# A change to a kernel

A Trainium2 kernel in raw Bass. Each change is traced through the code before it is run; then its result is given, and at the end why.

## The inputs

From the reference program:

~~~python
kernel_name = 'mk_sandwich_d1_jaxref_r4_83e46d'
_drawn_inputs = setup_inputs
def setup_inputs(seed: int=0):
    np.random.seed(seed)
    _w = jnp.asarray
    def _L0_attn_setup():
        import jax, jax.numpy as jnp
        import numpy as np
        D_MODEL = 256
        NUM_HEADS = 16
        HEAD_DIM = D_MODEL // NUM_HEADS
        key = jax.random.key(seed)
        ks = jax.random.split(key, 5)
        B, S = (1, 1024)
        scale = 0.02
        return {'x': jax.random.normal(ks[0], (B, S, D_MODEL), dtype=jnp.float32), 'w_q': jax.random.normal(ks[1], (D_MODEL, D_MODEL), dtype=jnp.float32) * scale, 'w_k': jax.random.normal(ks[2], (D_MODEL, D_MODEL), dtype=jnp.float32) * scale, 'w_v': jax.random.normal(ks[3], (D_MODEL, D_MODEL), dtype=jnp.float32) * scale, 'w_o': jax.random.normal(ks[4], (D_MODEL, D_MODEL), dtype=jnp.float32) * scale}
    _L0_attn_in = _L0_attn_setup()
    def _L0_ffn_setup():
        import jax, jax.numpy as jnp
        import numpy as np
        DIM = 256
        def _reference_tuple_inner(x, W_r, W_k, W_v, mu_r, mu_k):
            B, T, C = x.shape
            x_prev = jnp.concatenate([jnp.zeros((B, 1, C), x.dtype), x[:, :-1, :]], axis=1)
            xr = mu_r * x + (1.0 - mu_r) * x_prev
            xk = mu_k * x + (1.0 - mu_k) * x_prev
            r = jax.nn.sigmoid(jnp.einsum('btc,dc->btd', xr, W_r))
            k = jnp.einsum('btc,dc->btd', xk, W_k)
            k_act = jnp.square(jax.nn.relu(k))
            out = r * jnp.einsum('btc,dc->btd', k_act, W_v)
            new_state = x[:, -1, :]
            return (out, new_state)
        key = jax.random.key(seed)
        ks = jax.random.split(key, 6)
        B, T, C = (8, 512, DIM)
        x = jax.random.normal(ks[0], (B, T, C), dtype=jnp.float32)
        s = 1.0 / np.sqrt(C)
        W_r = jax.random.uniform(ks[1], (C, C), jnp.float32, -s, s)
        W_k = jax.random.uniform(ks[2], (C, C), jnp.float32, -s, s)
        W_v = jax.random.uniform(ks[3], (C, C), jnp.float32, -s, s)
        mu_r = jax.random.uniform(ks[4], (C,), jnp.float32)
        mu_k = jax.random.uniform(ks[5], (C,), jnp.float32)
        return {'x': x, 'W_r': W_r, 'W_k': W_k, 'W_v': W_v, 'mu_r': mu_r, 'mu_k': mu_k}
    _L0_ffn_in = _L0_ffn_setup()
    _d = {'L0_attn_x': _L0_attn_in['x'], 'L0_attn_w_q': _L0_attn_in['w_q'], 'L0_attn_w_k': _L0_attn_in['w_k'], 'L0_attn_w_v': _L0_attn_in['w_v'], 'L0_attn_w_o': _L0_attn_in['w_o'], 'L0_ffn_W_r': _L0_ffn_in['W_r'], 'L0_ffn_W_k': _L0_ffn_in['W_k'], 'L0_ffn_W_v': _L0_ffn_in['W_v'], 'L0_ffn_mu_r': _L0_ffn_in['mu_r'], 'L0_ffn_mu_k': _L0_ffn_in['mu_k']}
    _x0 = _d['L0_attn_x']
    _d['L0_attn_x'] = jax.random.normal(jax.random.fold_in(jax.random.key(seed), 1), (8, 1024, 256), dtype=_x0.dtype)
    del _x0
    return _d
def setup_inputs(seed=0):
    import zlib
    import numpy as np
    out = dict(_drawn_inputs(seed))
    spreads = {}
    factors = {}
    for name, (base, spread) in spreads.items():
        noise = np.random.default_rng([zlib.crc32(name.encode()), seed]).standard_normal(out[name].shape)
        drawn = base * np.exp(spread * noise) if base else spread * noise
        out[name] = jnp.asarray(drawn.astype(out[name].dtype))
    for name, factor in factors.items():
        out[name] = (out[name] * factor).astype(out[name].dtype)
    return out
~~~

## The kernel

This version passes the check below. Parts that the changes do not touch are left out, as marked.

~~~python
from contextlib import ExitStack
import itertools
import concourse.bass as bass
import numpy as np
from concourse import mybir
F32 = mybir.dt.float32
F32R = mybir.dt.float32r
I32 = mybir.dt.int32
ALU = mybir.AluOpType
ACT = mybir.ActivationFunctionType
AX = mybir.AxisListType
B, S, D, H = 8, 1024, 256, 16
EPS = 1e-5
SCALE = 0.25
RANGE = 40.0
TERMS = ((0, 0), (0, 1), (1, 0))
Q_RUNS = ((0, 0, 2), (2, 1, 1))
K_RUNS = ((0, 0, 1), (1, 0, 2))
ROWS, SHIFT = 50, 48
W_NAMES = ("wq", "wk", "wv", "wo", "wkf", "wvf", "wr")
UNITS = 2 * B
STEPS = 32 * UNITS
PAIRED = 12
# ... lines 24 to 26 left out
EVEN = "V3 T0 y0 y1 Q00 K00 T1 z Q01 K01 k0 k1 r0 r1 v0 v1"
ODD = "Q10 K10 y0 y1 Q11 K11 V0 z V1 V2 k0 k1 r0 r1 v0 v1"
FIRST = {2: "V2", 3: "K01", 4: "V3", 5: "Q10", 6: "K10", 7: "K11", 8: "Q01", 9: "Q11", 12: "T0", 18: "T1", 20: "Q00",
         22: "K00", 24: "Q01", 26: "K01"}
NEXT_TO_LAST = {2: "V3", 4: "y0", 6: "y1", 14: "z", 20: "k0", 22: "k1", 24: "r0", 26: "r1", 28: "v0", 30: "v1"}
# ... lines 32 to 38 stand in the diff
FIRST_SPREADS = {2: [(1, (0, 1), (0,))], 6: [(1, (1,), (1,))], 7: [(2, (0, 1), (0,))], 8: [(2, (1,), (1,))],
                 10: [(3, (0, 1), (0,)), (3, (1,), (1,))], 16: [(qd, (0,), (1,)) for qd in range(4)]}
def owner(word, u):
    if word[0] in "TQK" or word in ("V0", "V1", "V2"):
# ... lines 43 to 45 left out
    word, n = piece
# ... lines 47 to 50 left out
    return dict(k1=(i + 2,), v0=(i + 1,), v1=(i + 2,), T00=(i + 1,), T10=(i + 1,)).get(word, ())
# ... lines 52 to 65 left out
    for i, (u, word) in begins.items():
        if word[0] in "Tz" and len(word) < 3:
            turns[i:i + 2] = [(word + str(c), owner(word, u)) for c in range(2)]
    for i, (u, word) in begins.items():
# ... lines 70 to 72 left out
        at = [i] if i < 9 else [i, i + 1]
# ... lines 74 to 79 left out
        for stage, j in enumerate(quad_at(g)):
# ... lines 81 to 90 left out
        for stage, j in enumerate(later_at(end[0][0], i) if end else ()):
# ... lines 92 to 94 left out
HALVES, TURNS, ENDS, RESTS = plan()
# ... lines 96 to 99 left out
def banks():
    of, freed = {}, {}
    free = [(4 + k, None) for k in range(3)]
    def take(user, banks_free):
        of[user], freed[user] = banks_free.pop(0)
    def left(piece):
        return of[piece], ("bank", piece)
    for word in ALONE:
# ... lines 108 to 110 left out
        for word in ALONE_IN.get(i, ()):
            take((word, 0), free)
            free.append(left((word, 0)))
        half = HALVES[i][0]
# ... lines 115 to 121 left out
    fifth, free = free[0], free[1:]
    at = {0: ("exp", PAIRED, 0), 1: ("exp", PAIRED, 1), 2: ("exp", PAIRED, 2), 3: ("exp", PAIRED, 3), 4: fifth[1]}
    number = [0, 1, 2, 3, fifth[0]]
    def take_for(i, j):
        k = HEAD_BANKS[i % 2][j]
        of[i, j], freed[i, j], at[k] = number[k], at[k], ("exp", i, j)
    for i in range(PAIRED, STEPS, 2):
# ... lines 129 to 134 left out
        elif HALVES[i][0]:
            take(HALVES[i][0][0], free)
        for user in ahead_heads(i):
# ... lines 138 to 151 stand in the diff
        return self
# ... lines 153 to 157 left out
        self.at, self.values, self.counting = {}, {}, True
    def up(self, sem, *names, by=1):
        value = self.values[sem.name] = self.values.get(sem.name, 0) + by
        for name in names:
            assert self.counting or self.at[name] == (sem, value), name
            self.at[name] = (sem, value)
        return sem, by
# ... lines 165 to 168 left out
        self.engine, self.events, self.passed = engine, events, {}
    def wait_ge(self, *names):
        highest = {}
        for name in names:
            sem, value = self.events.of(name)
            if sem is not None and value > highest.get(sem.name, (None, 0))[1]:
                highest[sem.name] = sem, value
        for key, (sem, value) in highest.items():
            if value > self.passed.get(key, 0):
                self.passed[key] = value
                self.engine.wait_ge(sem, value)
def sandwich_kernel(nc, x, wpack, consts, out):
    with ExitStack() as ctx:
        def sb(name, shape, dt=F32):
            return ctx.enter_context(nc.sbuf_tensor(name, shape, dt))
        def sem(name):
            return ctx.enter_context(nc.semaphore(name))
        WH = sb("WH", [128, 7, 2, 256], F32R)
        WL = sb("WL", [128, 7, 2, 256], F32R)
# ... lines 188 to 193 stand in the diff
        xB = [sb(f"xB{i}", [128, 4, 256]) for i in range(2)]
        xnT = [sb(f"xnT{i}", [128, 2, 1024], F32R) for i in range(2)]
        A = sb("A", [128, 1024])
        Bf = [sb(f"B{i}", [128, 1024], F32R) for i in range(2)]
        C = [sb(f"C{i}", [128, 1024], F32R) for i in range(2)]
        Z = sb("Z", [128, 2, 516])
        CC = sb("CC", [128, 2, 16, 32])
        On = sb("On", [128, 512])
        T = [sb(f"T{i}", [128, 512]) for i in range(2)]
        cT = [sb(f"cT{i}", [128, 1024], F32R) for i in range(2)]
        parts = [[sb(f"p{i}{j}", [128, 512])[:, :] for j in range(2)] for i in range(2)]
        parts.append([Z[:, :, :].rearrange("p a b -> p (a b)")[:, j * 512:j * 512 + 512] for j in range(2)])
        scratch = [sb(f"scratch{i}", [128, 512]) for i in range(3)]
        QS = [sb(f"QS{i}", [128, 2, 1024], F32R) for i in range(4)]
        KS = [sb(f"KS{i}", [128, 2, 1024], F32R) for i in range(4)]
        PT = [sb(f"PT{i}", [128, 4, 512]) for i in range(3)]
        V = [sb(f"V{i}", [128, 8, 16, 17]) for i in range(2)]
# ... lines 211 to 215 left out
        mvh = sb("mvh", [128, 4, 2])
        veh = sb("veh", [128, 4])
        rsh = sb("rsh", [128, 4])
        rec = sb("rec", [128, 16])
        gsm = sb("gsm", [128, 8])
        carry = sb("carry", [128, 2])
        flag = sb("flag", [1, 1], I32)
        mx = sb("mx", [128, 16])
        top_hi, top_lo = sb("top_hi", [16, 128]), mask[0:16, :]
        scr = nc.dram_tensor("scr", [2, 16, 2, 16, 1024], F32, kind="Internal").ap()
# ... lines 226 to 237 stand in the diff
        pieces = [(word, 0) for word in ALONE]
        for i in range(STEPS):
# ... lines 240 to 245 left out
        pe_wrote, act_wrote, dve_wrote, pool_wrote = (sem(f"{n}_wrote") for n in ("pe", "act", "dve", "pool"))
        consts_in, wide_in = sem("consts_in"), sem("wide_in")
        weights_in = [sem(f"weights_in{i}") for i in range(4)]
        xa_in = [sem(f"xa_in{i}") for i in range(2)]
        xb_in = [sem(f"xb_in{i}") for i in range(2)]
        out_stored = [sem(f"out_stored{i}") for i in range(2)]
# ... lines 252 to 257 stand in the diff
        up = events.up
        def wait_all(e, names):
            for name in names:
                e.wait_ge(*events.of(name))
        def weights_here(w):
            return "weights_in", W_NAMES.index(w) // 2
        def part_of(piece):
            def buffer(p):
                return "QK".index(p[0][0]) if p[1] else SENT.index(p[0]) % 3
            mine = [p for p in pieces if p[0][0] in "QK" and buffer(p) == buffer(piece)]
            at = mine.index(piece)
            return buffer(piece), mine[at - 1] if at else None
        def in_quad(b, qd, i, n):
# ... lines 271 to 276 stand in the diff
            kind, at = word[0], [int(d) for d in word[1:]]
            name = dict(Q="wq", K="wk", V="wv", y="wo", k="wkf", r="wr", v="wvf").get(kind)
            w = None if name is None else W_NAMES.index(name)
            src = dict(Q=xnT, K=xnT, V=xnT, D=xnT, E=xnT, y=cT, k=C, r=Bf, v=C)[kind]
# ... lines 281 to 302 left out
        def tensor(e):
# ... lines 304 to 340 left out
            def alone(piece):
                if piece[0][0] in "Tz":
                    turn(piece)
                    return
                operands_here(piece)
                if freed[piece]:
                    p.wait_ge(freed[piece])
                for cols, still, moving, start, stop in moving_of(*piece)(rows_of(2)):
                    ins = e.matmul(PM[bank[piece]][:, cols], still, moving, start=start, stop=stop,
                                   skip_group_check=True)
                ins.then_inc(*up(pe_wrote, ("piece", piece)))
# ... lines 352 to 432 left out
            def period(i):
# ... lines 434 to 446 left out
                if ahead:
# ... lines 448 to 451 left out
                    for one in ahead[1:3]:
                        score(*one)
# ... lines 454 to 461 stand in the diff
                for t in range(2):
# ... lines 463 to 484 left out
            for i in range(PAIRED):
# ... lines 486 to 492 left out
                scores(i + 1, 1)
# ... lines 494 to 505 stand in the diff
                if i >= STEPS:
                    return
                j, k, at = numbers[0], numbers[-1], bank[i, numbers[0]]
# ... lines 509 to 518 left out
            def first(word):
# ... lines 520 to 538 left out
                elif word[0] == "V":
                    g, = at
                    p.wait_ge(("V_ones",))
                    e.activation(V[0][:, 2 * g:2 * g + 2, :, 0:16], m[:, :].rearrange("p (t h r) -> p t h r", t=2, h=16),
                                 ACT.Copy).then_inc(*up(act_wrote, ("bank", piece), ("V", 0, g)))
                else:
                    u, _ = part_of(piece)
                    e.activation(parts[u][0].bitcast(F32R), m[:, :], ACT.Copy).then_inc(*up(act_wrote, ("hi", piece)))
# ... lines 547 to 558 stand in the diff
                p.wait_ge(("values", 8 * g + 7), ("On_turned", g - 1) if g else ("warm", 5))
# ... lines 560 to 563 left out
            def last_outputs(g):
                for h in range(2):
                    x_ = slice(256 * h, 256 * h + 256)
# ... lines 567 to 591 left out
            for i in range(PAIRED, STEPS, 2):
# ... lines 593 to 599 left out
                for (word, n), stage in ENDS[i + 1]:
                    if word[0] == "r":
                        sigmoids(n, int(word[1]))
# ... lines 603 to 640 stand in the diff
            def note(*names):
                return up(dve_wrote, *names)
            def quiet():
                return up(dve_wrote, ("dve", next(named)))
            def ln1_stats(b, g):
                ts = range(4 * g, 4 * g + 4)
# ... lines 647 to 657 left out
            def lower(dst, whole, hi, wait, *names):
                p.wait_ge(wait)
                e.tensor_tensor(dst, whole, hi, ALU.subtract).then_inc(*note(*names))
# ... lines 661 to 666 left out
                    e.tensor_scalar(place(w), place(w), 0.5, None, ALU.mult).then_inc(*note(("halved",)))
# ... lines 668 to 690 left out
            def norm_stats(what, u, g, src, *waits):
                for t in range(2):
                    p.wait_ge(*waits)
                    e.bn_stats(sth[:, 2 * g + t, :], src(t)).then_inc(*note((what, "stats", u, g, t)))
                for t in range(2):
                    p.wait_ge((what, "stats", u, g, t))
                    e.bn_aggr(mvh[:, 2 * g + t, :], sth[:, 2 * g + t, :]).then_inc(*note((what, "mean", u, g, t)))
            def normed(what, u, g, t, dst, src, *waits):
                n = 2 * g + t
                p.wait_ge((what, "r", u, g), *waits)
                e.tensor_scalar(dst, src, mvh[:, n, 0:1], rsh[:, n:n + 1], ALU.subtract, ALU.mult) \
                    .then_inc(*note((what, u, g, t)))
# ... lines 703 to 714 left out
                    e.tensor_copy(On[:, :], m[:, :]).then_inc(*note(("bank", piece)))
# ... lines 716 to 775 left out
            def last_quad():
# ... lines 777 to 782 left out
                def divided(h):
# ... lines 784 to 789 left out
                    e.tensor_tensor(CC[:, 1, y, 16:32], view[:, :, 0:16], over, ALU.mult) \
                        .then_inc(*note(("last_CC", h)))
# ... lines 792 to 819 stand in the diff
                        p.wait_ge(("off_taken", u - 1, g))
                    e.tensor_tensor(gsm[:, ts], mvh[:, ts, 0], rsh[:, ts], ALU.mult).then_inc(*note(("off", u, g)))
                    for t in range(2):
                        n = 2 * g + t
# ... lines 824 to 831 stand in the diff
                        normed("xn2", u, g, t, At[:, 2 * g + t, :], xB[hf][:, 2 * g + t, :], *a_free(u))
                    up(dve_wrote, ("xn2", u, g), by=0)
# ... lines 834 to 838 left out
            def mixed(u, c, dst, col, wait, name, *more):
                p.wait_ge(wait, *more)
                e.scalar_tensor_tensor(out=dst, in0=scratch[(1 + 4 * u + c) % 3][:, :], scalar=mu[:, col + c:col + c + 1],
                                       in1=Z[:, c, 0:512], op0=ALU.mult, op1=ALU.add).then_inc(*note(name))
            def after_z(piece, stage):
# ... lines 844 to 856 stand in the diff
                        e.memset(Z[:, c, 0:1], 0.0).then_inc(*note(("Z0", u, c)))
# ... lines 858 to 867 stand in the diff
                elif stage < 3:
                    c, both = stage - 1, slice((stage - 1) * 512, stage * 512)
# ... lines 870 to 874 left out
                    e.tensor_copy(C[0][:, both], A[:, both]).then_inc(*note(("xk_hi", u, c)))
# ... lines 876 to 880 left out
                    e.tensor_copy(Bf[0][:, both], diff).then_inc(*note(("xr_hi", u, c)))
                    lower(Bf[1][:, both], diff, Bf[0][:, both].bitcast(F32), ("xr_hi", u, c), ("xr", u, c),
                          ("lent", 1 + 4 * u + c))
            def last_mix(u):
                both = [slice(0, 512), slice(512, 1024)]
# ... lines 886 to 926 stand in the diff
                (word, u), g = piece, int(piece[0][1])
                for n in (2 * g, 2 * g + 1):
                    p.wait_ge(("xn2", u, g), ("off", u, g))
                    e.tensor_scalar(xB[u % 2][:, n, :], xB[u % 2][:, n, :], gsm[:, n:n + 1], None, ALU.subtract) \
# ... lines 931 to 940 stand in the diff
                    norm_stats("v", u, g, lambda t: At[:, 2 * g + t, :], ("product", u, g))
# ... lines 942 to 951 stand in the diff
            e.memset(On[:, :], 1.0).then_inc(*note(("On", "ones")))
            e.memset(V[0][:, :, :, 16:17], 1.0).then_inc(*quiet())
            e.memset(V[1][:, :, :, 16:17], 1.0).then_inc(*note(("V_ones",)))
# ... lines 955 to 994 left out
            for i in range(STEPS):
# ... lines 996 to 1010 left out
                if hf == 1 and s in LN1_AT and b + 2 < B:
# ... lines 1012 to 1028 stand in the diff
                ts = slice(2 * g, 2 * g + 2)
                p.wait_ge((what, "mean", u, g, 1))
                e.tensor_scalar(veh[:, ts], mvh[:, ts, 1], EPS, None, ALU.add).then_inc(*up(pool_wrote, (what, "v", u, g)))
                p.wait_ge((what, "v", u, g))
                e.tensor_tensor(rsh[:, ts], veh[:, ts], half[:, 0:2], ALU.pow) \
                    .then_inc(*up(pool_wrote, (what, "r", u, g)))
# ... lines 1035 to 1063 left out
                    e.tensor_tensor(r, r, r, ALU.mult).then_inc(*up(pool_wrote, ("square", n, t)))
# ... lines 1065 to 1079 left out
            for i in range(STEPS):
                u, s = i // 32, i % 32
                b, hf = u // 2, u % 2
                for piece, stage in ENDS[i] + RESTS[i]:
                    after(piece, stage)
                if u == 0 and s in (4, 6):
# ... lines 1086 to 1094 stand in the diff
            lately = {0: [], 1: []}
# ... lines 1096 to 1161 left out
            for i in range(STEPS):
# ... lines 1163 to 1171 left out
                for (word, n), stage in RESTS[i]:
                    if word == "v1" and stage == 1:
# ... lines 1174 to 1179 stand in the diff
                if b + 2 < B and (hf, s) == (0, 20):
# ... lines 1181 to 1194 left out
        for engine in (tensor, scalar, vector, gpsimd, sync):
            engine(Blank())
        events.counting, events.values = False, {}
# ... lines 1198 to 1203 left out
def kernel(**inputs):
# ... lines 1205 to 1208 left out
    def rows(a, order=_np.arange(256)):
# ... lines 1210 to 1218 left out
    wpack = _np.ascontiguousarray(_np.concatenate(packed + mus + wide, axis=1))
    consts = _np.concatenate([(p[:, None] == p[None, :]), (p[:, None] // 16 == p[None, :] // 16)],
                             axis=1).astype(_np.float32)
    arrays = {"x_dram": _np.ascontiguousarray(inputs["L0_attn_x"]), "w_dram": wpack, "c_dram": consts}
    nc = _bacc.Bacc("TRN2", target_bir_lowering=False, num_devices=1, dynamic_dma_scratch_size=256)
    args = [nc.dram_tensor(n, a.shape, _mybir.dt.from_np(a.dtype), kind="ExternalInput").ap()
# ... lines 1225 to 1229 left out
~~~

## The check

Each version is built for the chip and then run in the instruction-level simulator with its race detector on. The run must end, and the outputs must be finite and agree with the reference within bounds. A version can fail by a data race, a semaphore race, a deadlock, NaN or inf, wrong values, a read of memory that it has not written, or a refusal by the build. The simulator fills memory that was never written with NaN and refuses most reads of bytes that still belong to an earlier tile. The race detector takes semaphore waits and drains, with what follows from them, as order. Queue order serves between TensorE's matmuls and transposes, except in the row-tile case below; on another engine it does not order a compute instruction's write after an earlier compute instruction's read, whatever the distance. It also counts as data races, when nothing orders them, two engines on one PSUM bank and 32-partition quadrant, reads included; two matmuls from different row tiles of one tiling mode into one bank and quadrant; and two Pool instructions in which different Q7 cores both read or both write the same 16 partitions, the cores being counted from each operand's start partition. A wait on an engine's compute instruction covers its earlier compute instructions. Most reads of SBUF or PSUM bytes last written under another tensor's name are refused, padding included.

## Change 1, to the kernel above

~~~diff
--- before.py
+++ after.py
@@ -32,7 +32,7 @@
 LAST = {4: "y0", 6: "y1", 12: "z", 16: "k0", 18: "k1", 20: "r0", 22: "r1", 24: "v0", 26: "v1"}
 ALONE = ("T00", "T01", "D00", "E00", "T10", "D10", "T11", "E10", "V0", "E01", "E11")
 ALONE_IN = {0: ("V1", "Q00"), 1: ("K00",)}
-TAIL = ("y0", "y1", "z0", "z1", "k0", "k1", "r0", "r1", "v0", "v1")
+TAIL = ("y0", "z00", "z01", "k00", "k01", "r0", "v0", "y1", "z10", "z11", "k10", "k11", "r1", "v1")
 SENT = ("Q00", "K00", "K01", "Q10", "K10", "K11", "Q01", "Q11")
 LN1_AT = (3, 5, 26, 28)
 SPREAD_AT = (12, 18, 26)
@@ -138,14 +138,16 @@
             take_for(*user)
         if not TURNS[i]:
             free += [left(piece) for piece, _ in ENDS[i + 1]]
-    of[TAIL[0], UNITS - 1], freed[TAIL[0], UNITS - 1] = number[4], at[4]
-    for word in TAIL:
-        if word != TAIL[0]:
-            take((word, UNITS - 1), free)
-        if word == "z0":
-            free += [left((f"y{t}", UNITS - 1)) for t in range(2)]
-        if word[0] != "y":
-            free.append(left((word, UNITS - 1)))
+    u = UNITS - 1
+    of["y0", u], freed["y0", u] = number[4], at[4]
+    take(("y1", u), free)
+    for word, k in (("z00", 0), ("z01", 1), ("z10", 3)):
+        of[word, u], freed[word, u] = k, at[k]
+    take(("z11", u), free)
+    of["k01", u], freed["k01", u] = 2, at[2]
+    of["k11", u], freed["k11", u] = 7, ("last_On", 1)
+    for word, before in (("k00", "y0"), ("k10", "y1"), ("r0", "z00"), ("v0", "z01"), ("r1", "z10"), ("v1", "z11")):
+        of[word, u], freed[word, u] = left((before, u))
     return of, freed
 class Blank:
     def same(self, *args, **named):
@@ -188,6 +190,7 @@
         ident = sb("ident", [128, 128])
         mask = sb("mask", [128, 128])
         mu = sb("mu", [128, 4])
+        others = sb("others", [128, 4])
         ones = sb("ones", [128, 1])
         half = sb("half", [128, 8])
         xA = sb("xA", [128, 8, 256])
@@ -226,12 +229,14 @@
         PB = ctx.enter_context(nc.psum_tensor("M", [128, 7, 512], F32))
         PO = ctx.enter_context(nc.psum_tensor("O", [128, 512], F32))
         PS = [PB[:, 2 * i:2 * i + 2, :] for i in range(2)]
-        PM = [PB[:, k, :] for k in range(7)]
+        PM = [*(PB[:, k, :] for k in range(7)), PO[:, :]]
         At = A[:, :].rearrange("p (t c) -> p t c", t=4)
         xb_flat = [xB[i][:, :, :].rearrange("p t c -> p (t c)") for i in range(2)]
         wide = CC[:, :, :, :].rearrange("p m y r -> p (m y r)")
         idle = xA[:, 0:2, :].rearrange("p t c -> p (t c)")
         m0, m1 = PS[0][:, 0, 0:256], PS[0][:, 1, 0:256]
+        whole, acts, gates = (X[:, :, :].rearrange("p a b -> p (a b)") for X in (xA, PT[0], PT[1]))
+        mixes = V[0][:, :, :, :].rearrange("p t h r -> p (t h r)")[:, 0:2048]
         gram = scratch[0][:, 0:256]
         heads = [(b, qd, hf, kt) for b in range(B) for hf in range(2) for qd in range(4) for kt in range(8)]
         bank, freed = banks()
@@ -252,6 +257,7 @@
         quad_in = [sem(f"quad_in{i}") for i in range(4)]
         first_in = [sem(f"first_in{i}") for i in range(10)]
         rows_in, rows0_in = sem("rows_in"), sem("rows0_in")
+        whole_in = sem("whole_in")
         part_stored = [sem(f"part_stored{i}") for i in range(3)]
         top_pe, top_dve, top_sp = sem("top_pe"), sem("top_dve"), sem("top_sp")
         events = Events()
@@ -271,6 +277,12 @@
             if b == qd == 0 and not (i == 0 and n == 1):
                 return [("direct", i, p, n) for p in range(2)]
             return [("in_quad", b, qd, i, n)]
+        def whole_of(w, c, cols=slice(0, 256)):
+            at = 512 * (W_NAMES.index(w) - 3) + 256 * c
+            return whole[:, at + cols.start:at + cols.stop]
+        def group(buffer, second, g, c=None, t=None):
+            at = 1024 * second + 512 * g + (0 if c is None else 256 * c) + (0 if t is None else 128 * t)
+            return buffer[:, at:at + (512 if c is None else 256 if t is None else 128)]
         def rows_of(a):
             return slice(64 * a, 64 * a + 64) if a < 2 else slice(0, 128)
         def moving_of(word, n):
@@ -454,8 +466,78 @@
                 halves()
                 for one in ahead[3:5]:
                     score(*one)
+                if not ahead:
+                    tail_y_begins(0)
                 values(i)
                 values(i + 1)
+            u = UNITS - 1
+            def tail_y_begins(g):
+                piece, w = (f"y{g}", u), W_NAMES.index("wo")
+                p.wait_ge(("cT", u, 0, 0), ("cT", u, 0, 1), ("parted", "wo"))
+                if freed[piece]:
+                    p.wait_ge(freed[piece])
+                for t in range(2):
+                    tokens = slice((2 * g + t) * 128, (2 * g + t) * 128 + 128)
+                    for k, (i, j) in enumerate(TERMS):
+                        ins = e.matmul(PM[bank[piece]][:, 256 * t:256 * t + 256], cT[i][:, tokens], (WH, WL)[j][:, w, 0, :],
+                                       start=(k == 0), stop=False, skip_group_check=True)
+                ins.then_inc(*up(pe_wrote, ("half", piece)))
+            def tail_y(g):
+                piece = (f"y{g}", u)
+                p.wait_ge(("last_T", g), ("whole",))
+                for t in range(2):
+                    at = 256 * g + 128 * t
+                    ins = e.matmul(PM[bank[piece]][:, 256 * t:256 * t + 256], T[1][:, at:at + 128], whole_of("wo", 1),
+                                   start=False, stop=True, skip_group_check=True)
+                ins.then_inc(*up(pe_wrote, ("piece", piece)))
+            def tail_z(g):
+                for c in range(2):
+                    piece = (f"z{g}{c}", u)
+                    m = PM[bank[piece]]
+                    if freed[piece]:
+                        p.wait_ge(freed[piece])
+                    if g == 0:
+                        p.wait_ge(("carry", u - 1, c), ("consts",))
+                        e.matmul(m[:, 0:1], ident[:, :], carry[:, c:c + 1], start=True, stop=True) \
+                            .then_inc(*up(pe_wrote, ("before", u, g, c)))
+                    else:
+                        p.wait_ge(("xn2", u, 0, 1))
+                        e.matmul(m[:, 0:1], At[:, 1, c * 128:c * 128 + 128], ident[:, 127:128], start=True, stop=True) \
+                            .then_inc(*up(pe_wrote, ("before", u, g, c)))
+                for t in range(2):
+                    for c in range(2):
+                        piece = (f"z{g}{c}", u)
+                        p.wait_ge(("xn2", u, g, t))
+                        e.transpose(PM[bank[piece]][:, 1 + 128 * t:129 + 128 * t],
+                                    At[:, 2 * g + t, c * 128:c * 128 + 128], ident[:, :]) \
+                            .then_inc(*up(pe_wrote, *([("piece", piece)] if t else [("z_first", piece)])))
+            def tail_k(g):
+                for mt in range(2):
+                    piece = (f"k{g}{mt}", u)
+                    p.wait_ge(freed[piece])
+                    for c in range(2):
+                        p.wait_ge(("xk", u, g, c))
+                        e.matmul(PM[bank[piece]][:, 0:256],
+                                 whole_of("wkf", c, slice(128 * mt, 128 * mt + 128)), group(mixes, 0, g, c),
+                                 start=(c == 0), stop=(c == 1)) \
+                            .then_inc(*up(pe_wrote, ("piece" if c else "k_first", piece)))
+            def tail_gate(word, g):
+                piece = (f"{word}{g}", u)
+                p.wait_ge(freed[piece])
+                if word == "r":
+                    p.wait_ge(("xr", u, g, 0), ("xr", u, g, 1))
+                else:
+                    p.wait_ge(("kact", u, g, 0), ("kact", u, g, 1), ("halved", "whole"))
+                for t in range(2):
+                    for c in range(2):
+                        rows = group(mixes, 1, g, c, t) if word == "r" else group(acts, 0, g, c, t)
+                        ins = e.matmul(PM[bank[piece]][:, 256 * t:256 * t + 256], rows,
+                                       whole_of("wr" if word == "r" else "wvf", c), start=(c == 0), stop=(c == 1))
+                ins.then_inc(*up(pe_wrote, ("piece", piece)))
+            def fill(n):
+                for k in range(n):
+                    p.wait_ge(*[("exp", STEPS - n_, j) for n_ in (1, 2) for j in range(4)], ("xn", B - 1, 0))
+                    e.matmul(PS[1][:, 0, :], ident[:, :], idle, start=True, stop=True)
             warmed = itertools.count()
             warm(3)
             for n, m in ((0, m0), (1, m1)):
@@ -494,12 +576,21 @@
                 values(i)
             for i in range(PAIRED, STEPS, 2):
                 period(i)
-            for fillers, words in ((3, ("y0", "y1")), (8, ("z0", "z1")), (5, TAIL[4:])):
-                for k in range(fillers):
-                    p.wait_ge(*[("exp", STEPS - n, j) for n in (1, 2) for j in range(4)], ("xn", B - 1, 0))
-                    e.matmul(PS[1][:, 0, :], ident[:, :], idle, start=True, stop=True)
-                for word in words:
-                    alone((word, UNITS - 1))
+            tail_y_begins(1)
+            fill(2)
+            tail_y(0)
+            fill(1)
+            tail_y(1)
+            fill(8)
+            tail_z(0)
+            fill(1)
+            tail_k(0)
+            tail_z(1)
+            tail_gate("r", 0)
+            tail_k(1)
+            tail_gate("v", 0)
+            tail_gate("r", 1)
+            tail_gate("v", 1)
         def scalar(e):
             p = Program(e, events)
             def exponentials(i, *numbers):
@@ -547,12 +638,8 @@
             def sigmoids(u, g):
                 piece = (f"r{g}", u)
                 p.wait_ge(("piece", piece))
-                if u == UNITS - 1:
-                    p.wait_ge(("values", STEPS - 1))
-                    sg = PT[0][:, g, :]
-                else:
-                    p.wait_ge(("mixed", u, 0), ("mixed", u, 1), ("carry", u, 0), ("carry", u, 1))
-                    sg = Z[:, :, :].rearrange("p a b -> p (a b)")[:, g * 512:g * 512 + 512]
+                p.wait_ge(("mixed", u, 0), ("mixed", u, 1), ("carry", u, 0), ("carry", u, 1))
+                sg = Z[:, :, :].rearrange("p a b -> p (a b)")[:, g * 512:g * 512 + 512]
                 e.activation(sg, PM[bank[piece]][:, :], ACT.Tanh, scale=0.5) \
                     .then_inc(*up(act_wrote, ("bank", piece), ("sig", u, g)))
             def outputs(g):
@@ -603,38 +690,39 @@
                 exponentials(i + 2, 2, 3)
                 exponentials(i + 3, 1)
             last_outputs(STEPS // 8 - 1)
-            u, tail = UNITS - 1, UNITS * 8
-            for h in range(2):
-                to = slice(512 + 256 * h, 768 + 256 * h)
-                p.wait_ge(("last_T", h), ("piece", ("y1", u - 1)))
-                e.activation(cT[0][:, to], T[1][:, 256 * h:256 * h + 256], ACT.Copy) \
-                    .then_inc(*up(act_wrote, ("last_cT_hi", h)))
-            for c in range(2):
-                piece = (f"z{c}", u)
-                p.wait_ge(("piece", piece), ("product", u - 1, 1))
-                e.activation(Z[:, c, 1:513], PM[bank[piece]][:, :], ACT.Copy) \
-                    .then_inc(*up(act_wrote, ("bank", piece), ("Z", u, c)))
-            for t in range(2):
-                cols = slice(512 * t, 512 * t + 512)
-                p.wait_ge(("sum_k", u, t), ("piece", ("v1", u - 1)))
-                e.activation(C[0][:, cols], A[:, cols], ACT.Copy).then_inc(*up(act_wrote, ("xk_hi", u, t)))
-            for t in range(2):
-                cols = slice(512 * t, 512 * t + 512)
-                p.wait_ge(("mixed", u, t), ("piece", ("r1", u - 1)))
-                e.activation(Bf[0][:, cols], scratch[(1 + 4 * u + t) % 3][:, :], ACT.Copy) \
-                    .then_inc(*up(act_wrote, ("xr_hi", u, t)))
-            for t in range(2):
-                piece, n = (f"k{t}", u), 1 + 4 * u + 2 + t
-                p.wait_ge(("piece", piece), ("lent", n - 3))
-                e.activation(scratch[n % 3][:, :], PM[bank[piece]][:, :], ACT.Relu) \
-                    .then_inc(*up(act_wrote, ("bank", piece), ("relu", u, t)))
-            for t in range(2):
-                cols = slice(512 * t, 512 * t + 512)
-                p.wait_ge(("square", u, t), ("piece", ("k1", u)))
-                e.activation(C[0][:, cols], scratch[(1 + 4 * u + 2 + t) % 3][:, :], ACT.Copy) \
-                    .then_inc(*up(act_wrote, ("kact_hi", u, t)))
-            for g in range(2):
-                sigmoids(u, g)
+            u = UNITS - 1
+            def scaled(name, col, g):
+                for c in range(2):
+                    piece = (f"z{g}{c}", u)
+                    p.wait_ge(("piece", piece), ("consts",), *([("xk", u, g, c)] if name == "r" else []))
+                    e.activation(group(mixes, name == "r", g, c), PM[bank[piece]][:, 1:257], ACT.Identity,
+                                 scale=mu[:, col + c:col + c + 1]).then_inc(*up(act_wrote, ("scaled", name, g, c)))
+            def tail_sigmoids(g):
+                piece = (f"r{g}", u)
+                p.wait_ge(("piece", piece))
+                e.activation(group(gates, 0, g), PM[bank[piece]][:, :], ACT.Tanh, scale=-0.5) \
+                    .then_inc(*up(act_wrote, ("sig", u, g)))
+            def centred(g):
+                for t in range(2):
+                    n = 2 * g + t
+                    p.wait_ge(("v", "mean", u, g, t))
+                    e.activation(group(gates, 1, g, t), group(acts, 1, g, t), ACT.Identity, scale=-1.0, bias=mvh[:, n, 0:1]) \
+                        .then_inc(*up(act_wrote, ("centred", g, t)))
+            def tail_relu(g):
+                for mt in range(2):
+                    p.wait_ge(("piece", (f"k{g}{mt}", u)))
+                    e.activation(group(acts, 0, g, mt), PM[bank[f"k{g}{mt}", u]][:, 0:256], ACT.Relu) \
+                        .then_inc(*up(act_wrote, ("relu", u, g, mt)))
+            scaled("k", 2, 0)
+            scaled("r", 0, 0)
+            tail_relu(0)
+            scaled("k", 2, 1)
+            scaled("r", 0, 1)
+            tail_relu(1)
+            tail_sigmoids(0)
+            centred(0)
+            tail_sigmoids(1)
+            centred(1)
         def vector(e):
             p = Program(e, events)
             named = itertools.count()
@@ -792,28 +880,21 @@
                     p.wait_ge(("last_CC", h))
                     e.transpose(at[:, x_], CC[:, 1, y, :].rearrange("p y r -> p (y r)")) \
                         .then_inc(*note(("last_T", h)))
-                def rest(h):
-                    x_, to = slice(256 * h, 256 * h + 256), slice(512 + 256 * h, 768 + 256 * h)
-                    lower(cT[1][:, to], at[:, x_], cT[0][:, to].bitcast(F32), ("last_cT_hi", h), ("cT", UNITS - 1, 1, h))
                 turned(0)
                 divided(0)
                 turned(1)
-                rest(0)
                 divided(1)
-                rest(1)
             def a_free(u):
                 return [("added", u - 1, 1)] if u else []
             def after_y(piece, stage):
                 (word, u), g = piece, int(piece[0][1])
-                hf, m, ts = u % 2, PM[bank[piece]], slice(2 * g, 2 * g + 2)
-                copy, here = A[:, 512 * g:512 * g + 512], ("piece", piece)
-                if stage == 0 and u < UNITS - 1:
+                hf, ts = u % 2, slice(2 * g, 2 * g + 2)
+                m = A[:, 512 * g:512 * g + 512]
+                if stage == 0:
                     p.wait_ge(("piece", piece), *a_free(u))
-                    e.tensor_copy(copy, m[:, :]).then_inc(*note(("bank", piece)))
-                if u < UNITS - 1:
-                    m, here = copy, ("bank", piece)
+                    e.tensor_copy(m, PM[bank[piece]][:, :]).then_inc(*note(("bank", piece)))
                 if stage == 0:
-                    norm_stats("y", u, g, lambda t: m[:, t * 256:t * 256 + 256], here)
+                    norm_stats("y", u, g, lambda t: m[:, t * 256:t * 256 + 256], ("bank", piece))
                 elif stage == 1:
                     p.wait_ge(("y", "r", u, g), ("y", "mean", u, g, 1))
                     if u:
@@ -824,8 +905,7 @@
                         p.wait_ge(("y", "r", u, g), ("xB", u), ("off", u, g))
                         e.scalar_tensor_tensor(out=xB[hf][:, n, :], in0=m[:, t * 256:t * 256 + 256],
                                                scalar=rsh[:, n:n + 1], in1=xB[hf][:, n, :], op0=ALU.mult, op1=ALU.add) \
-                            .then_inc(*note(*([("bank", piece)] if t and u == UNITS - 1 else []),
-                                            *([("with_y", u, g)] if t else [("with_y_first", u, g)])))
+                            .then_inc(*note(("with_y", u, g) if t else ("with_y_first", u, g)))
                     norm_stats("xn2", u, g, lambda t: xB[hf][:, 2 * g + t, :], ("with_y", u, g))
                 else:
                     for t in range(2):
@@ -844,13 +924,12 @@
                 (word, u), c = piece, int(piece[0][1])
                 m = PM[bank[piece]]
                 if stage == 0:
-                    if u < UNITS - 1:
-                        p.wait_ge(("piece", piece))
-                        if u:
-                            p.wait_ge(("product", u - 1, 1))
-                        else:
-                            p.wait_ge(*[("stored", (w, 0)) for w in SENT if SENT.index(w) % 3 == 2][-1:])
-                        e.tensor_copy(Z[:, c, 1:513], m[:, :]).then_inc(*note(("bank", piece), ("Z", u, c)))
+                    p.wait_ge(("piece", piece))
+                    if u:
+                        p.wait_ge(("product", u - 1, 1))
+                    else:
+                        p.wait_ge(*[("stored", (w, 0)) for w in SENT if SENT.index(w) % 3 == 2][-1:])
+                    e.tensor_copy(Z[:, c, 1:513], m[:, :]).then_inc(*note(("bank", piece), ("Z", u, c)))
                     if u % 2 == 0:
                         if u:
                             p.wait_ge(("product", u - 1, 1))
@@ -858,10 +937,9 @@
                     else:
                         p.wait_ge(("carry", u - 1, c))
                         e.tensor_copy(Z[:, c, 0:1], carry[:, c:c + 1]).then_inc(*note(("Z0", u, c)))
-                    if u < UNITS - 1:
-                        p.wait_ge(("Z", u, c), ("Z0", u, c))
-                        e.tensor_copy(carry[:, c:c + 1], Z[:, c, 512:513]).then_inc(*note(("carry", u, c)))
-                    if u >= UNITS - 2:
+                    p.wait_ge(("Z", u, c), ("Z0", u, c))
+                    e.tensor_copy(carry[:, c:c + 1], Z[:, c, 512:513]).then_inc(*note(("carry", u, c)))
+                    if u == UNITS - 2:
                         difference(u, c)
                         if c:
                             last_mix(u)
@@ -886,41 +964,31 @@
                 diff = [scratch[(1 + 4 * u + t) % 3][:, :] for t in range(2)]
                 for t in range(2):
                     mixed(u, t, A[:, both[t]], 2, ("difference", u, t), ("sum_k", u, t), ("piece", ("z1", u)))
-                if u < UNITS - 1:
-                    for t in range(2):
-                        p.wait_ge(("sum_k", u, t), ("piece", ("v1", u - 1)))
-                        e.tensor_copy(C[0][:, both[t]], A[:, both[t]]).then_inc(*note(("xk_hi", u, t)))
+                for t in range(2):
+                    p.wait_ge(("sum_k", u, t), ("piece", ("v1", u - 1)))
+                    e.tensor_copy(C[0][:, both[t]], A[:, both[t]]).then_inc(*note(("xk_hi", u, t)))
                 for t in range(2):
                     lower(C[1][:, both[t]], A[:, both[t]], C[0][:, both[t]].bitcast(F32), ("xk_hi", u, t), ("xk", u, t))
                 for t in range(2):
                     mixed(u, t, diff[t], 0, ("sum_k", u, t), ("mixed", u, t))
-                if u < UNITS - 1:
-                    for t in range(2):
-                        p.wait_ge(("mixed", u, t), ("piece", ("r1", u - 1)))
-                        e.tensor_copy(Bf[0][:, both[t]], diff[t]).then_inc(*note(("xr_hi", u, t)))
+                for t in range(2):
+                    p.wait_ge(("mixed", u, t), ("piece", ("r1", u - 1)))
+                    e.tensor_copy(Bf[0][:, both[t]], diff[t]).then_inc(*note(("xr_hi", u, t)))
                 for t in range(2):
                     lower(Bf[1][:, both[t]], diff[t], Bf[0][:, both[t]].bitcast(F32), ("xr_hi", u, t), ("xr", u, t),
                           ("lent", 1 + 4 * u + t))
-            def squared(u, t):
-                r = scratch[(1 + 4 * u + 2 + t) % 3][:, :]
-                p.wait_ge(("relu", u, t))
-                e.tensor_tensor(r, r, r, ALU.mult).then_inc(*note(("square", u, t)))
             def after_k(piece, stage):
                 (word, u), t = piece, int(piece[0][1])
                 n = 1 + 4 * u + 2 + t
                 if stage == 0:
-                    if u == UNITS - 1:
-                        squared(u, t)
-                        return
                     p.wait_ge(("piece", piece), ("lent", n - 3))
                     e.tensor_scalar(scratch[n % 3][:, :], PM[bank[piece]][:, :], 0.0, None, ALU.max) \
                         .then_inc(*note(("bank", piece), ("relu", u, t)))
                     return
                 for t in range(2):
                     r, cols = scratch[(1 + 4 * u + 2 + t) % 3][:, :], slice(512 * t, 512 * t + 512)
-                    if u < UNITS - 1:
-                        p.wait_ge(("square", u, t), ("piece", piece))
-                        e.tensor_copy(C[0][:, cols], r).then_inc(*note(("kact_hi", u, t)))
+                    p.wait_ge(("square", u, t), ("piece", piece))
+                    e.tensor_copy(C[0][:, cols], r).then_inc(*note(("kact_hi", u, t)))
                     lower(C[1][:, cols], r, C[0][:, cols].bitcast(F32), ("kact_hi", u, t), ("kact", u, t),
                           ("lent", 1 + 4 * u + 2 + t))
             def after_r(piece, stage):
@@ -931,10 +999,9 @@
                         .then_inc(*note(*([("off_taken", u, g)] if n % 2 else [("off_first", u, g)])))
             def after_v(piece, stage):
                 (word, u), g = piece, int(piece[0][1])
-                hf, ts, cols = u % 2, slice(2 * g, 2 * g + 2), slice(512 * g, 512 * g + 512)
+                cols = slice(512 * g, 512 * g + 512)
                 if stage == 0:
-                    sg = PT[0][:, g, :] if u == UNITS - 1 else \
-                        Z[:, :, :].rearrange("p a b -> p (a b)")[:, g * 512:g * 512 + 512]
+                    sg = Z[:, :, :].rearrange("p a b -> p (a b)")[:, g * 512:g * 512 + 512]
                     p.wait_ge(("piece", piece), ("sig", u, g), ("xk", u, 0), ("xk", u, 1))
                     e.scalar_tensor_tensor(out=A[:, cols], in0=sg, scalar=1.0, in1=PM[bank[piece]][:, :], op0=ALU.add,
                                            op1=ALU.mult).then_inc(*note(("bank", piece), ("product", u, g)))
@@ -942,10 +1009,6 @@
                     return
                 for t in range(2):
                     normed("v", u, g, t, At[:, 2 * g + t, :], At[:, 2 * g + t, :])
-                if u == UNITS - 1:
-                    p.wait_ge(("v", u, g, 1), ("off_taken", u, g))
-                    e.tensor_tensor(xB[hf][:, ts, :], xB[hf][:, ts, :], At[:, ts, :], ALU.add) \
-                        .then_inc(*note(("added", u, g)))
             after = dict(T=after_T, Q=after_QK, K=after_QK, V=after_V, q=after_quad, y=after_y, z=after_z, k=after_k,
                          r=after_r, v=after_v)
             flags = []
@@ -1012,17 +1075,72 @@
                     k = LN1_AT.index(s)
                     (ln1_stats, ln1_norm)[k % 2](b + 2, k // 2)
             u = UNITS - 1
+            def tail_stats(what, g, src, *waits):
+                ts = slice(2 * g, 2 * g + 2)
+                norm_stats(what, u, g, src, *waits)
+                p.wait_ge((what, "mean", u, g, 1))
+                e.tensor_scalar(veh[:, ts], mvh[:, ts, 1], EPS, None, ALU.add).then_inc(*note((what, "v", u, g)))
+            def tail_y_stats(g):
+                tail_stats("y", g, lambda t: PM[bank[f"y{g}", u]][:, 256 * t:256 * t + 256], ("piece", (f"y{g}", u)))
+            def tail_y_added(g):
+                piece, ts = (f"y{g}", u), slice(2 * g, 2 * g + 2)
+                p.wait_ge(("y", "r", u, g), ("off_taken", u - 1, g))
+                e.tensor_tensor(gsm[:, ts], mvh[:, ts, 0], rsh[:, ts], ALU.mult).then_inc(*note(("off", u, g)))
+                for t in range(2):
+                    n = 2 * g + t
+                    p.wait_ge(("xB", u))
+                    e.scalar_tensor_tensor(out=xB[1][:, n, :], in0=PM[bank[piece]][:, t * 256:t * 256 + 256],
+                                           scalar=rsh[:, n:n + 1], in1=xB[1][:, n, :], op0=ALU.mult, op1=ALU.add) \
+                        .then_inc(*note(*([("bank", piece), ("with_y", u, g)] if t else [("with_y_first", u, g)])))
+                p.wait_ge(("off", u, g))
+                tail_stats("xn2", g, lambda t: xB[1][:, 2 * g + t, :], ("with_y", u, g))
+            def tail_normed(g):
+                for t in range(2):
+                    normed("xn2", u, g, t, At[:, 2 * g + t, :], xB[1][:, 2 * g + t, :], *a_free(u))
+            def tail_mixed(name, col, g):
+                for c in range(2):
+                    piece, to = (f"z{g}{c}", u), group(mixes, name == "r", g, c)
+                    p.wait_ge(("scaled", name, g, c), ("others",))
+                    e.scalar_tensor_tensor(out=to, in0=PM[bank[piece]][:, 0:256], scalar=others[:, col + c:col + c + 1],
+                                           in1=to, op0=ALU.mult, op1=ALU.add) \
+                        .then_inc(*note(("x" + name, u, g, c), *([("bank", piece)] if name == "r" else [])))
+            def tail_k_act(g):
+                for mt in range(2):
+                    k = group(acts, 0, g, mt)
+                    p.wait_ge(("relu", u, g, mt))
+                    e.tensor_tensor(k, k, k, ALU.mult).then_inc(*note(("kact", u, g, mt)))
+            def tail_product(g):
+                to = group(acts, 1, g)
+                p.wait_ge(("piece", (f"v{g}", u)), ("sig", u, g))
+                e.scalar_tensor_tensor(out=to, in0=group(gates, 0, g), scalar=1.0, in1=PM[bank[f"v{g}", u]][:, :],
+                                       op0=ALU.subtract, op1=ALU.mult).then_inc(*note(("product", u, g)))
+                tail_stats("v", g, lambda t: group(acts, 1, g, t), ("product", u, g))
+            def tail_added(g):
+                for t in range(2):
+                    n = 2 * g + t
+                    p.wait_ge(("v", "r", u, g), ("centred", g, t), ("off_taken", u, g))
+                    e.scalar_tensor_tensor(out=xB[1][:, n, :], in0=group(gates, 1, g, t), scalar=rsh[:, n:n + 1],
+                                           in1=xB[1][:, n, :], op0=ALU.mult, op1=ALU.add) \
+                        .then_inc(*note(("added", u, g) if t else ("added_first", u, g)))
+            p.wait_ge(("consts",))
+            e.tensor_scalar(others[:, :], mu[:, :], -1.0, 1.0, ALU.mult, ALU.add).then_inc(*note(("others",)))
             last_quad()
-            for stage in range(3):
-                for word in ("y0", "y1"):
-                    after_y((word, u), stage)
-            for word in ("z0", "z1", "k0", "k1"):
-                after[word[0]]((word, u), 0)
-            after_k(("k1", u), 1)
-            for word in ("r0", "r1", "v0", "v1"):
-                after[word[0]]((word, u), 0)
-            for word in ("v0", "v1"):
-                after_v((word, u), 1)
+            tail_y_stats(0)
+            tail_y_stats(1)
+            tail_y_added(0)
+            tail_y_added(1)
+            tail_normed(0)
+            tail_mixed("k", 2, 0)
+            tail_normed(1)
+            tail_mixed("r", 0, 0)
+            tail_k_act(0)
+            tail_mixed("k", 2, 1)
+            tail_mixed("r", 0, 1)
+            tail_k_act(1)
+            tail_product(0)
+            tail_added(0)
+            tail_product(1)
+            tail_added(1)
         def gpsimd(e):
             p = Program(e, events)
             def rsqrt(what, u, g):
@@ -1086,9 +1204,27 @@
                     ln1_rsqrt(1, s // 2 - 2)
                 if hf == 1 and s in LN1_AT[::2] and b + 2 < B:
                     ln1_rsqrt(b + 2, LN1_AT.index(s) // 2)
-            for what in ("y", "xn2", "v"):
-                for g in range(2):
-                    rsqrt(what, UNITS - 1, g)
+            u = UNITS - 1
+            def tail_rsqrt(what, g):
+                ts = slice(2 * g, 2 * g + 2)
+                p.wait_ge((what, "v", u, g))
+                e.tensor_tensor(rsh[:, ts], veh[:, ts], half[:, 0:2], ALU.pow).then_inc(*up(pool_wrote, (what, "r", u, g)))
+            def off_taken(g):
+                for n in (2 * g, 2 * g + 1):
+                    p.wait_ge(("xn2", u, g, 1), ("off", u, g))
+                    e.tensor_scalar(xB[1][:, n, :], xB[1][:, n, :], gsm[:, n:n + 1], None, ALU.subtract) \
+                        .then_inc(*up(pool_wrote, ("off_taken" if n % 2 else "off_first", u, g)))
+            p.wait_ge(("whole",))
+            e.tensor_scalar(whole[:, 1024:1536], whole[:, 1024:1536], 0.5, None, ALU.mult) \
+                .then_inc(*up(pool_wrote, ("halved", "whole")))
+            tail_rsqrt("y", 0)
+            tail_rsqrt("y", 1)
+            tail_rsqrt("xn2", 0)
+            tail_rsqrt("xn2", 1)
+            off_taken(0)
+            off_taken(1)
+            tail_rsqrt("v", 0)
+            tail_rsqrt("v", 1)
         def sync(e):
             p = Program(e, events)
             flags = []
@@ -1174,6 +1310,9 @@
                         p.wait_ge(("added", n, 0), ("added", n, 1))
                         e.dma_start(out[n // 2, n % 2 * 512:n % 2 * 512 + 512, :].rearrange("(t p) c -> p t c", p=128),
                                     xB[n % 2][:, :, :]).then_inc(*up(out_stored[n % 2], ("out", n), by=16))
+                if i == STEPS - 16:
+                    p.wait_ge(("piece", ("T11", B - 1)))
+                    e.dma_start(whole, wpack[:, 1536:3584]).then_inc(*up(whole_in, ("whole",), by=16))
                 if u == 0:
                     for work in FIRST_SPREADS.get(s, ()):
                         spread(0, *work, first.pop())
~~~

### Trace

1. Hunks in the diff's order.
 - TAIL has new words. It splits z and k into four pieces each.
 - `banks()` puts y0 in the fifth bank, z00/z01/z10 in 0/1/3, k01 in 2 and k11 in 7. y1 and z11 come from the free list. The remaining pieces inherit banks.
 - New SBUF `others` [128,4], 16 bytes per partition. `PM[7]` now names PO.
 - `whole` is a view of all of `xA`. `acts` and `gates` are views of PT[0] and PT[1]. `mixes` is a view of V[0]. New semaphore `whole_in`.
 - New helpers `whole_of` and `group`.
 - PE gets `tail_y_begins`, `tail_y`, `tail_z`, `tail_k`, `tail_gate` and `fill`, and a new tail order.
 - ACT gets a new tail: scaled, relu, sigmoids, centred.
 - DVE drops its last-unit branches and `rest`, and gets a new tail.
 - Pool gets halving, rsqrt and off_taken. Sync gets one DMA into `whole` at `STEPS - 16`.

2. Weight layout. `wpack[:, 1536:3584]` is 2048 columns, as wide as `whole` (8*256). 1536 = 3*512, so the order is wo, wkf, wvf, wr, and `whole_of` subtracts 3. wvf is at 1024:1536, the range Pool halves under `("whole",)`. `tail_gate("v")` waits for `("halved", "whole")`. The indexing closes.

3. Does the DMA overwrite live xn data? It waits for `("piece", ("T11", B - 1))`. The T pieces are the PE's transposes of the last batch, and T11 is the last of them; PE order covers the earlier ones. That closes for the transposes. One more reader of `xA` remains: `idle = xA[:, 0:2, :]`, which is `whole[:, 0:512]`, the wo block.

4. Readers of `idle` in the tail. `fill` has `e.matmul(PS[1][:, 0, :], ident[:, :], idle, ...)`. Its waits are the eight `("exp", STEPS - n_, j)` and `("xn", B - 1, 0)`. None is `("whole",)`. The PE's tail order is `tail_y_begins(1)`, `fill(2)`, `tail_y(0)`, `fill(1)`, and so on. The PE's first printed wait on `("whole",)` is in `tail_y(0)`, after `fill(2)`.

5. Could another wait order the DMA before `fill(2)`? `tail_y_begins` waits for cT 0/0 and 0/1, `("parted", "wo")` and the bank's release. For the last exponentials, ACT needs scores, which need Q and K of batch 7. Pool waits for `("whole",)` only after its step loop, and what it publishes next (halved, then y rsqrt) follows in time anything that `fill(2)` awaits. DVE's tail has no `whole` wait. `("last_T", g)` is awaited only in `tail_y`. Sync merely issues the DMA, and issue is not completion. The Trainium skill's DMA page says that only the full semaphore increment means the data has landed, and that DMAs on one queue are not ordered in completion. None of the waits named here is on the count of a DMA that SP issues after the copy.

6. Is the order the other way, all reads before the write? No: the DMA waits only for T11 of batch 7, long before the last exponentials, and `fill(2)` waits for the exponentials of steps 510 and 511. The DMA is issued at step 496. Its write of partitions 0-127, first 512 columns of `xA`, and the matmul's read of those bytes are unordered. This is a race on SBUF. The later fills come after `tail_y(0)` and are ordered.

7. The y group. `tail_y_begins` runs t=0 with k=0,1,2 on columns 0:256, then t=1 with `start=(k == 0)` on 256:512 of the same bank. Is the t=0 partial sum safe? The Trainium skill's PSUM page says the first-matmul flag clears the written bits over the whole 2 KiB bank on the quadrants written. So t=1's start clears the bits of columns 0:256. In `tail_y`, t=0 then runs with `start=False` and finds clear bits. It overwrites, and the half from cT is lost. For t=1 the bits stand and the sum is right. Token tiles 0 and 2 of the last unit would thus get only the second half of wo's contraction. That is finite and wrong, a second fault.

8. Other banks. `fill` writes bank 2. k01 takes bank 2 with `at[2]`, and the last `fill(1)` precedes `tail_k(0)` on the PE, so no filler follows k01. z00/z01/z10 wait for their exponentials. k11 waits for `("last_On", 1)` before it writes PO. These close.

9. ACT against DVE on the z banks. `scaled("k")` reads after the piece. `tail_mixed("k")` waits for scaled c. `scaled("r")` waits for `("xk", u, g, c)`, and `tail_mixed("r")` waits for that in turn. The two engines alternate per bank. r0 and v0 inherit z00 and z01 only after `("bank", piece)` from the r mix. Closed.

10. `tail_z` writes column 0 with start, then transposes to columns 1:129 and 129:257. Transposes do not accumulate here, and each destination is written once. The mix reads 0:256 as the previous token and 1:257 as the current one. For g=1 the previous token comes from `At[:, 1, ...]` times ident column 127, which selects row 127 of tile 1. Correct.

11. `mixes` in V[0]: batch 7 uses the odd V buffer, and ACT's first write follows the z00 piece, which the PE issues after the last values. 2048 columns fit in 8*16*17 = 2176. PT[0] and PT[1] are rewritten after k0 and r0, also behind the last values. Closed.

12. Signs: tanh with -0.5 minus 1 is -(1+tanh(0.5r)), so the product is negated. `centred` gives mean minus value, which restores the sign. With wvf halved, the product is -sigmoid times v. Closed.

13. Weighing. Two faults stand. The unordered DMA write against `fill(2)`'s read of `idle` is met first in the run and does not depend on timing for a detector that counts semaphore order. The cleared written bits would show only when the outputs are compared. The forecast is a data race on `xA`, with wrong values as the second candidate.

Verdict before the run: it fails with a data race (chance of passing: 7 in 100).

### Result

The version failed with a data race.

~~~text
RaceCondition: Single-core race (core 0)
READ(xA) without proper synchronization with prior op WRITE(xA) that updates whole_in to 16, but this READ only waited on whole_in >= 0. The prior op is SDMA packets on HWDGE queue of SP (qSPDynamicHW) engines 0,1,2,3,4,5,6,7,8,9,10,11,12,13,14,15 (#472 on engine 0).
Prior Instruction I-1740 :  SP DMACopy out=[dt.float32@xA_set:[[2048, 128], [1, 2048]]] in=[dt.float32@w_dram_set+1536:[[4612, 128], [1, 2048]]] queue=qSPDynamicHW mode=Copy oob_is_err=True cce_op=AluOpType.bypass single_packet=False ant_dge_precooked=True  update:S[whole_in]+=16
Current Instruction I-26113 :  PE Matmult out=[dt.float32@M_set+1024:[[3584, 128], [1, 512]]] in=[dt.float32@xA_set:[[2048, 128], [1, 512]], dt.float32@ident_set:[[128, 128], [1, 128]]] start_tensor_calc=True stop_tensor_calc=True tile_size=(128, 128) tile_position=(0, 0) 
~~~

## Trying a fix

Steps 4 to 6 found it: I-1740 is the copy into `whole`, which raises `whole_in` to 16, and I-26113 is a `fill(2)` matmul that reads `idle` with `whole_in` at 0. `fill` needs the wait. Step 7's `start=(k == 0)` in `tail_y_begins` is a second printed fault and is mended too.

~~~diff
--- before.py
+++ after.py
@@ -481,5 +481,5 @@
                     for k, (i, j) in enumerate(TERMS):
                         ins = e.matmul(PM[bank[piece]][:, 256 * t:256 * t + 256], cT[i][:, tokens], (WH, WL)[j][:, w, 0, :],
-                                       start=(k == 0), stop=False, skip_group_check=True)
+                                       start=(t == 0 and k == 0), stop=False, skip_group_check=True)
                 ins.then_inc(*up(pe_wrote, ("half", piece)))
             def tail_y(g):
@@ -537,5 +537,5 @@
             def fill(n):
                 for k in range(n):
-                    p.wait_ge(*[("exp", STEPS - n_, j) for n_ in (1, 2) for j in range(4)], ("xn", B - 1, 0))
+                    p.wait_ge(*[("exp", STEPS - n_, j) for n_ in (1, 2) for j in range(4)], ("whole",))
                     e.matmul(PS[1][:, 0, :], ident[:, :], idle, start=True, stop=True)
             warmed = itertools.count()
~~~

Every filler now follows the full count of `whole_in`, so its read of `idle` is ordered after the copy. The copy depends only on T11, so no cycle arises. The single start in each y bank clears both halves; t=1 then overwrites on clear bits, and `tail_y` adds to both sums. The bank walk shows no later fault. What remains is a race in the long tail that the first one hid, or a fault resting on left-out lines. Chance of passing: 80 in 100.

The patched version passed the check.

The run confirms the wait on `("whole",)` as the cure for the race; the patched version was not run on a chip. What it gives up is the freedom of `fill(2)` to run before the weights land; a filler operand outside `xA` would keep it. The start hunk was not tested alone. "The copy depends only on T11" is too narrow: `if i == STEPS - 16:` stands in SP's step loop, behind its earlier waits. Nor does the message give the value of `whole_in` at the read, as "with `whole_in` at 0" has it: it says that the read had waited only for `whole_in >= 0`.

## Why change 1 failed

A read of bytes that a DMA writes must be ordered after the DMA, for instance by its own wait on the DMA's count or one that it follows, or else before it. The Trainium skill's DMA page says that data has landed only at the full increment. The change adds the copy into `whole`; before it the filler's `("xn", B - 1, 0)` was enough, and that version passes.

On a chip the read is equally unordered, but the filler's product goes to bank 2, whose columns 0:256 k01 later overwrites with `start=(c == 0)`, and nothing reads the bank's other columns after it. By the code, the race itself therefore spoils no output; not run.

The trace in hindsight. Steps 4 to 6 decided it. The result settles that no other wait orders the pair, which step 5 argued partly through omitted PE and scalar lines. Step 7 named a second fault, which the patched version does not have: its start is `(t == 0 and k == 0)`. Its effect in the failing version was not run, since the race came first.

Step 5 claims too much in "what it publishes next (halved, then y rsqrt) follows in time anything that `fill(2)` awaits". That holds for the y rsqrt of group 0, which needs the y piece that the PE issues in `tail_y(0)`, after `fill(2)`. It is not shown for `("halved", "whole")`: Pool's halving waits in its tail only for `("whole",)`, and no printed wait puts it after the last exponentials. The conclusion of step 5 stands all the same, because no `fill(2)` wait depends on Pool's tail.

To carry over. When a change loads new data by DMA into a buffer that an old dummy or filler instruction still reads under another view, check that each such reader is ordered after that DMA's full semaphore count, by its own wait or one that it follows, or is finished before the DMA is issued. When one matmul group is split across two column ranges of one PSUM bank and finished later, check that no later matmul with the start flag reaches the same bank and quadrants while an earlier range's sum is still unfinished.
